# A change to a kernel

A Trainium2 kernel in raw Bass. Each change is traced through the code before it is run; then its result is given, and at the end why.

## The inputs

From the reference program:

~~~python
kernel_name = 'mk_flamingo_gated_d1_seqx_r4_7b8cae'
~~~

The reference program's inputs, by name, type and shape:

~~~text
x: float32 [4, 512, 512]
ctx_1024: float32 [4, 512, 256]
g_xattn: float32 [1]
g_ffn: float32 [1]
L0_xattn_Wq: float32 [128, 256]
L0_xattn_bq: float32 [128]
L0_xattn_Wk: float32 [128, 256]
L0_xattn_bk: float32 [128]
L0_ffn_weight: float32 [512, 512]
L0_ffn_gamma: float32 [512]
L0_ffn_beta: float32 [512]
L0_ffn_ln_weight: float32 [512]
L0_ffn_ln_bias: float32 [512]
~~~

## The kernel

This version passes the check below. Parts that the changes do not touch are left out, as marked.

~~~python
import concourse.bass as bass
from concourse import mybir
from contextlib import ExitStack
def flamingo_block_kernel(nc, x, x_t, ctx_t, g_xattn, g_ffn, wq_t, bq, wk_t, bk,
                          weight_t, gamma, beta, ln_weight, ln_bias_t, out):
    f32 = mybir.dt.float32
    f32r = mybir.dt.float32r
    ALU = mybir.AluOpType
    ACT = mybir.ActivationFunctionType
    AX = mybir.AxisListType
    P = 128
    B, L, N = x.shape
    C = ctx_t.shape[1]
    D = wq_t.shape[1]
    T = L // P
    KN = N // P
    KC = C // P
    EPS = 1e-5
    WARM = 7
    HALF = T // 2
    es = ExitStack()
    with es:
        def sb(name, shape, dt=f32):
            return es.enter_context(nc.sbuf_tensor(name, shape, dt))
        def pb(name, shape):
            return es.enter_context(nc.psum_tensor(name, shape, f32))
        def sem(name):
            return es.enter_context(nc.semaphore(name))
# ... lines 29 to 42 left out
        lnb_col = sb("lnb_col", [P, KN])
        lnb = sb("lnb", [P, KN, P], f32r)
        gates = sb("gates", [P, 2])
        tanh_g = sb("tanh_g", [P, 2])
        w_maxes = sb("w_maxes", [P, KN])
        w_max = sb("w_max", [P, 1])
        w_scale = sb("w_scale", [P, 1])
# ... lines 50 to 55 left out
        x_sb = sb("x_sb", [P, T, N])
# ... lines 57 to 70 left out
        mv1 = sb("mv1", [P, T, 2])
        unread = sb("unread", [P, 2, N])
        neg_mean1 = sb("neg_mean1", [P, T])
        sq_sum1 = sb("sq_sum1", [P, T])
        var1 = sb("var1", [P, T])
        rstd1 = sb("rstd1", [P, T])
        y_scale = sb("y_scale", [P, T])
        y_bias = sb("y_bias", [P, T])
        st2 = sb("st2", [P, T, 6])
        mv2 = sb("mv2", [P, T, 2])
        var2 = sb("var2", [P, T])
        rstd2 = sb("rstd2", [P, T])
        x1 = sb("x1", [P, T, N])
        zw = sb("zw", [P, T, N])
# ... lines 85 to 89 left out
        ps_y = [pb(f"ps_y{i}", [P, L]) for i in range(2)]
# ... lines 91 to 95 left out
        gates_in = sem("gates_in")
# ... lines 97 to 100 left out
        x_in = [sem(f"x_in{t}") for t in range(T)]
        xt_in = [sem(f"xt_in{t}") for t in range(T)]
        out_stored = [sem(f"out_stored{t}") for t in range(T)]
        ident_done = sem("ident_done")
        tanh_done = sem("tanh_done")
# ... lines 106 to 110 left out
        lnb_done = sem("lnb_done")
# ... lines 112 to 136 left out
        mean1_done = sem("mean1_done")
        square1_done = sem("square1_done")
        var1_done = sem("var1_done")
        scale1_done = sem("scale1_done")
        x_biased = sem("x_biased")
        later_zeroed = sem("later_zeroed")
        rstd1_done = sem("rstd1_done")
        ln1_done = sem("ln1_done")
        x1_done = sem("x1_done")
        stat1 = sem("stat1")
        stat2 = sem("stat2")
        rstd2_done = sem("rstd2_done")
        zw_done = sem("zw_done")
        x1b_done = sem("x1b_done")
        out_done = sem("out_done")
        last_out_done = sem("last_out_done")
        last_stored = sem("last_stored")
        STAT2 = 2 * T + 2
        block = es.enter_context(nc.Block())
        score_first = (ps_score[0], ps_score[1], ps_turn[0], ps_turn[1])
        prob_first = (ps_score[0], ps_score[1], ps_ffn[0], ps_y[1])
# ... lines 158 to 160 left out
        half_bank = (ps_ffn[T % 2], ps_score[0])
        def is_first(b):
            return b == 0
        def prob_bank(b, t):
            return (prob_first if is_first(b) else prob_later)[t]
        def score_bank(b, t):
            return score_first[t] if is_first(b) else ps_score[t % 2]
        @block.sync
        def _(sp):
            def load_ctx(b):
                for k in range(KC):
                    sp.dma_start(ctx_sb[:, b, k, :], ctx_t[b, k * P:(k + 1) * P, :]).then_inc(ctx_in[b][k], 16)
            def load_xt(b, t):
                sp.dma_start(xt_raw[:, t, :, :], x_t[b, t, :, :, :]).then_inc(xt_in[t], 16)
            def load_x(b, t):
                sp.dma_start(x_sb[:, t, :], x[b, t * P:(t + 1) * P, :]).then_inc(x_in[t], 16)
            def store(b, t):
                sp.wait_ge(out_done, T * b + t + 1)
                sp.dma_start(out[b, t * P:(t + 1) * P, :], x1[:, t, :]).then_inc(out_stored[t], 16)
            for t in range(T):
                sp.sem_inc(out_stored[t], 16)
            sp.dma_start(wq_sb[:, :, :], wq_t.rearrange("(k p) d -> p k d", p=P)).then_inc(wq_in, 16)
            load_ctx(0)
            sp.dma_start(wk_sb[:, :, :], wk_t.rearrange("(k p) d -> p k d", p=P)).then_inc(wk_in, 16)
            load_ctx(1)
            for b in range(2, B):
                load_ctx(b)
            for t in range(T):
                load_x(0, t)
            for t in range(T):
                load_xt(0, t)
            for k in range(KN):
# ... lines 193 to 196 left out
            def load_next(b, t):
                sp.wait_ge(x1_done, T * b + t + 1)
                load_x(b + 1, t)
                sp.wait_ge(xt_lo_done, T * b + t + 1)
                load_xt(b + 1, t)
# ... lines 202 to 231 left out
        def _(pe):
            def project(b, j):
                if proj_bank[b] is ps_turn:
                    pe.wait_ge(exp_done, T)
                bank = proj_bank[b][j]
                if b == 0 or (b, j) == (1, 0):
                    for k in range(KC):
                        if j == 0:
                            pe.wait_ge(ctx_in[b][k], 16)
                        mm = pe.matmul(bank[:, :], (wq_sb, wk_sb)[j][:, k, :], ctx_sb[:, b, k, :],
                                       start=(k == 0), stop=(k == KC - 1))
                    mm.then_inc(proj_ready, 1)
                    return
                w_hi, w_lo = ((wq_hi, wq_lo), (wk_hi, wk_lo))[j]
                i = b - 1
                pe.wait_ge(w_lo_done, 2)
                pe.wait_ge(ctx_hi_done[i], 1)
                for n, (lhs, rhs) in enumerate(((w_hi, ctx_hi), (w_lo, ctx_hi), (w_hi, ctx_lo))):
                    if n == 2:
                        pe.wait_ge(ctx_lo_done, i + 1)
                    for k in range(KC):
                        mm = pe.matmul(bank[:, :], lhs[:, k, :], rhs[:, i, k, :],
                                       start=(n == 0 and k == 0), stop=(n == 2 and k == KC - 1))
                mm.then_inc(proj_ready, 1)
            def scores(b, t):
                if t == 0:
                    pe.wait_ge(proj_lo, 2 * (b + 1))
                if not is_first(b) and t >= 2:
                    pe.wait_ge(exp_done, T * b + t - 1)
                for i, (lhs, rhs) in enumerate(((q_hi, k_hi), (q_hi, k_lo), (q_lo, k_hi))):
                    mm = pe.matmul(score_bank(b, t)[:, :], lhs[:, b, t * P:(t + 1) * P], rhs[:, b, :],
                                   start=(i == 0), stop=(i == 2))
                mm.then_inc(score_ready, 1)
            def turn(bank, src, ready):
                for k in range(KN):
                    mm = pe.transpose(bank[:, k * P:(k + 1) * P], src[:, k * P:(k + 1) * P], ident[:, :])
                mm.then_inc(ready, 1)
            def turn_prob(b, t):
                pe.wait_ge(prob_done, T * b + t + 1)
                if is_first(b):
                    if t >= 2:
                        pe.wait_ge(proj_lo, (5, 4)[t - 2])
                elif t < 2:
                    pe.wait_ge(exp_done, T * b + t + 3)
                else:
                    pe.wait_ge(x1_done, T * (b - 1) + t + 1)
                turn(prob_bank(b, t), prob[:, t, :], pt_ready)
            def turn_ffn(b, t):
                pe.wait_ge(zw_done, T * b + t + 1)
                turn(ps_turn[t % 2], zw[:, t, :], zt_ready)
            def attend(b, t):
# ... lines 283 to 285 left out
                        pe.wait_ge(pt_lo_done, T * b + 3)
                pe.wait_ge(xt_hi_done, T * b + t + 1)
                if t >= 2:
                    pe.wait_ge(x1_done, T * b + t - 1)
                for i, (lhs, rhs) in enumerate(((xt_hi, pt_hi), (xt_lo, pt_hi), (xt_hi, pt_lo))):
                    if i == 1:
                        pe.wait_ge(xt_lo_done, T * b + t + 1)
# ... lines 293 to 298 left out
            def feed(b, t):
                pe.wait_ge(zt_hi_done, T * b + t + 1)
                pe.wait_ge(ffn_evac, T * b + max(t, 1))
                if is_first(b) and t == 1:
                    pe.wait_ge(scale_done, 1)
                for i, lhs in enumerate((zt_hi, zt_lo)):
                    if i == 1:
                        pe.wait_ge(zt_lo_done, T * b + t + 1)
                    for k in range(KN):
                        mm = pe.matmul(ps_ffn[(t + 1) % 2][:, :], lhs[:, t % 2, k, :], w_sign[:, k, :],
                                       start=(k == 0 and i == 0), stop=(k == KN - 1 and i == 1))
                mm.then_inc(ffn_ready, 1)
            def spread_max():
                pe.wait_ge(wmax_done, KN + 1)
                pe.wait_ge(ffn_evac, 1)
                pe.transpose(ps_ffn[0][:, :P], w_max[:, 0:1].broadcast_to([P, P]), ident[:, :])\
                  .then_inc(max_spread, 1)
            def back(b):
                scores(b + 1, 0)
                attend(b, 1)
                scores(b + 1, 1)
                turn_ffn(b, 0)
                attend(b, 2)
                turn_ffn(b, 1)
                scores(b + 1, 2)
                scores(b + 1, 3)
                if is_first(b):
                    spread_max()
                feed(b, 0)
                attend(b, 3)
                turn_ffn(b, 2)
                turn_prob(b + 1, 0)
                turn_prob(b + 1, 1)
                turn_prob(b + 1, 2)
                feed(b, 1)
                turn_prob(b + 1, 3)
                feed(b, 2)
                turn_ffn(b, 3)
                attend(b + 1, 0)
                feed(b, 3)
# ... lines 339 to 363 left out
            project(0, 0)
            pe.wait_ge(wk_in, 16)
            project(0, 1)
            for t in range(T):
                scores(0, t)
            project(1, 0)
            project(1, 1)
            project(2, 0)
            project(2, 1)
# ... lines 373 to 380 left out
            pe.wait_ge(sign_done, 1)
            pe.wait_ge(lnb_done, 2)
            for k in range(KN):
                mm = pe.matmul(ps_ffn[0][:, :], lnb[:, k, :], w_sign[:, k, :],
# ... lines 385 to 390 left out
        def _(act):
            act.wait_ge(half_done, 1)
            nc.scalar.activation(table_in[:, :], neg_half[:, :], ACT.Tanh).then_inc(table_done, 1)
            act.wait_ge(table_done, 1)
            act.dma_start(bqk[:, 0:1], bq.rearrange("(p a) -> p a", a=1)).then_inc(bias_in, 16)
            act.dma_start(bqk[:, 1:2], bk.rearrange("(p a) -> p a", a=1)).then_inc(bias_in, 16)
            act.dma_start(gates[:, 0:1], g_xattn.rearrange("(a n) -> a n", a=1).broadcast_to([P, 1]))\
               .then_inc(gates_in, 16)
            act.dma_start(gates[:, 1:2], g_ffn.rearrange("(a n) -> a n", a=1).broadcast_to([P, 1]))\
               .then_inc(gates_in, 16)
            act.dma_start(lnb_col[:, :], ln_bias_t[:, :]).then_inc(gates_in, 16)
            def round_qk(b, j):
                dst = (q_hi, k_hi)[j][:, b, :]
                act.wait_ge(proj_ready, 2 * b + j + 1)
                nc.scalar.activation(dst, proj_bank[b][j][:, :], ACT.Identity,
                                     bias=bqk[:, j:j + 1]).then_inc(proj_hi, 1)
            def round_ctx(b):
                for k in range(KC):
                    act.wait_ge(ctx_in[b][k], 16)
                nc.scalar.activation(ctx_hi[:, b - 1, :, :], ctx_sb[:, b, :, :], ACT.Copy)\
                         .then_inc(ctx_hi_done[b - 1], 1)
            def exps(b, t):
                act.wait_ge(max_done, T * b + t + 1)
                nc.scalar.activation(prob[:, t, :], score_bank(b, t)[:, :], ACT.Exp,
                                     bias=neg_max[:, t:t + 1], accum_out=row_sum[:, t:t + 1])\
                         .then_inc(exp_done, 1)
            def normalise(b, t):
                act.wait_ge(inv_done, T * b + t + 1)
                nc.scalar.activation(prob[:, t, :], prob[:, t, :], ACT.Copy,
                                     scale=row_inv[:, t:t + 1]).then_inc(prob_done, 1)
            def split_xt(b, t):
                act.wait_ge(xt_in[t], 16 * (b + 1))
                act.wait_ge(y_ready, T * (b - 1) + t + 1)
                nc.scalar.activation(xt_hi[:, t, :, :], xt_raw[:, t, :, :], ACT.Copy)\
                         .then_inc(xt_hi_done, 1)
            def stats_x(b, t):
                act.wait_ge(x_in[t], 16 * (b + 1))
                nc.scalar.activation(unread[:, 0, :], x_sb[:, t, :], ACT.Copy, scale=-1.0 / N,
                                     accum_out=neg_mean1[:, t:t + 1]).then_inc(mean1_done, 1)
                act.wait_ge(mean1_done, HALF * (b - 1) + t + 1)
                if t > 0:
                    act.wait_ge(square1_done, HALF * (b - 1) + t)
                nc.scalar.activation(unread[:, 1, :], x_sb[:, t, :], ACT.Square, bias=neg_mean1[:, t:t + 1],
                                     accum_out=sq_sum1[:, t:t + 1]).then_inc(square1_done, 1)
            def bias_x(b):
                act.wait_ge(ln1_done, 2 * b + 1)
                for t in range(T):
                    nc.scalar.activation(x_sb[:, t, :], x_sb[:, t, :], ACT.Identity,
                                         bias=y_bias[:, t:t + 1]).then_inc(x_biased, 1)
            def turned_prob_hi(b, t):
                act.wait_ge(pt_ready, T * b + t + 1)
                nc.scalar.activation(pt_hi[:, :, t * P:(t + 1) * P],
                                     prob_bank(b, t)[:, :].rearrange("p (k m) -> p k m", k=KN), ACT.Copy)\
                         .then_inc(pt_hi_done, 1)
            def turned_ffn_hi(b, t):
                act.wait_ge(zt_ready, T * b + t + 1)
                nc.scalar.activation(zt_hi[:, t % 2, :, :],
                                     ps_turn[t % 2][:, :].rearrange("p (k m) -> p k m", k=KN), ACT.Copy)\
                         .then_inc(zt_hi_done, 1)
            def back(b):
                exps(b + 1, 0)
                stats_x(b + 1, 0)
                exps(b + 1, 1)
                normalise(b + 1, 0)
                turned_ffn_hi(b, 0)
                normalise(b + 1, 1)
                turned_ffn_hi(b, 1)
                exps(b + 1, 2)
                exps(b + 1, 3)
                normalise(b + 1, 2)
                normalise(b + 1, 3)
                split_xt(b + 1, 0)
                turned_ffn_hi(b, 2)
                turned_prob_hi(b + 1, 0)
                turned_prob_hi(b + 1, 1)
                turned_prob_hi(b + 1, 2)
                stats_x(b + 1, 1)
                turned_prob_hi(b + 1, 3)
                split_xt(b + 1, 1)
                split_xt(b + 1, 2)
                turned_ffn_hi(b, 3)
                split_xt(b + 1, 3)
                bias_x(b + 1)
            for arrived, w, hi in ((wq_in, wq_sb, wq_hi), (wk_in, wk_sb, wk_hi)):
                act.wait_ge(arrived, 16)
                nc.scalar.activation(hi[:, :, :], w[:, :, :], ACT.Copy).then_inc(w_hi_done, 1)
            act.wait_ge(bias_in, 16 * 2)
            round_qk(0, 0)
            round_qk(0, 1)
            exps(0, 0)
            round_ctx(2)
            exps(0, 1)
            exps(0, 2)
            round_qk(1, 0)
            exps(0, 3)
            act.wait_ge(gates_in, 16 * 3)
            nc.scalar.activation(tanh_g[:, :], gates[:, :], ACT.Tanh).then_inc(tanh_done, 1)
            nc.scalar.activation(lnb[:, :, :P // 2], lnb_col[:, :].unsqueeze(2).broadcast_to([P, KN, P // 2]),
                                 ACT.Copy).then_inc(lnb_done, 1)
            round_qk(1, 1)
            normalise(0, 0)
            normalise(0, 1)
# ... lines 493 to 499 left out
            for k in range(KN):
                act.wait_ge(w_in[k], 16)
            nc.scalar.activation(w_sign[:, :, :], w_raw[:, :, :], ACT.Sign).then_inc(sign_done, 1)
            round_qk(3, 1)
            bias_x(0)
            act.wait_ge(xt_hi_done, HALF)
            for t in range(HALF, T):
                act.wait_ge(xt_in[t], 16)
                nc.scalar.activation(xt_hi[:, t, :, :], xt_raw[:, t, :, :], ACT.Copy).then_inc(xt_hi_done, 1)
            act.wait_ge(rows_in, 48)
            nc.scalar.activation(shift[:, :], shift[:, :], ACT.Copy, scale=tanh_g[:, 1:2])\
                     .then_inc(shift_done, 1)
            act.wait_ge(ffn_ready, 1)
            nc.scalar.activation(shift_h[:, :], ps_ffn[0][:, :], ACT.Copy).then_inc(ffn_evac, 1)
            for b in range(B - 1):
                back(b)
            for t in range(T):
                turned_ffn_hi(B - 1, t)
        @block.vector
        def _(dve):
            def row_max(b, t):
                dve.wait_ge(score_ready, T * b + t + 1)
                nc.vector.tensor_reduce(neg_max[:, t:t + 1], score_bank(b, t)[:, :], AX.X, ALU.max,
                                        negate=True).then_inc(max_done, 1)
            def invert(b, t):
                dve.wait_ge(exp_done, T * b + t + 1)
                nc.vector.reciprocal(row_inv[:, t:t + 1], row_sum[:, t:t + 1]).then_inc(inv_done, 1)
            def rest_qk(b, j):
                dst = (q_lo, k_lo)[j][:, b, :]
                hi = (q_hi, k_hi)[j][:, b, :]
                dve.wait_ge(proj_hi, 2 * b + j + 1)
                nc.vector.scalar_tensor_tensor(out=dst, in0=proj_bank[b][j][:, :], scalar=bqk[:, j:j + 1],
                                               in1=hi.bitcast(f32), op0=ALU.add, op1=ALU.subtract)\
                         .then_inc(proj_lo, 1)
            def round_ctx(b):
                for k in range(KC):
                    dve.wait_ge(ctx_in[b][k], 16)
                nc.vector.tensor_copy(ctx_hi[:, b - 1, :, :], ctx_sb[:, b, :, :]).then_inc(ctx_hi_done[b - 1], 1)
            def stats_x(b, tiles):
                for t in tiles:
                    dve.wait_ge(x_in[t], 16 * (b + 1))
                    nc.vector.bn_stats(st1[:, t, :], x_sb[:, t, :]).then_inc(stat1, 1)
                dve.drain()
                for t in tiles:
                    nc.vector.bn_aggr(mv1[:, t, :], st1[:, t, :]).then_inc(stat1, 1)
            def var_x(b):
                first = is_first(b)
                cols = slice(0 if first else HALF, T)
                if not first:
                    dve.wait_ge(square1_done, HALF * b)
                    nc.vector.tensor_scalar(var1[:, :HALF], sq_sum1[:, :HALF], 1.0 / N, EPS,
                                            ALU.mult, ALU.add).then_inc(var1_done, 1)
                dve.wait_ge(stat1, 2 * T + 2 * HALF * b)
                nc.vector.tensor_scalar(var1[:, cols], mv1[:, cols, 1], EPS, None, ALU.add)\
                         .then_inc(var1_done, 1)
            def scale_x(b):
                first = is_first(b)
                cols = slice(0 if first else HALF, T)
                dve.wait_ge(rstd1_done, b + 1)
                nc.vector.tensor_scalar(y_scale[:, :], rstd1[:, :], tanh_g[:, 0:1], None, ALU.mult)\
                         .then_inc(scale1_done, 1)
                dve.wait_ge(scale1_done, b + 1)
                if not first:
                    nc.vector.tensor_tensor(y_bias[:, :HALF], neg_mean1[:, :HALF], y_scale[:, :HALF],
                                            ALU.mult).then_inc(ln1_done, 1)
                nc.vector.scalar_tensor_tensor(out=y_bias[:, cols], in0=mv1[:, cols, 0], scalar=-1.0,
                                               in1=y_scale[:, cols], op0=ALU.mult, op1=ALU.mult)\
                         .then_inc(ln1_done, 1)
            def add_y(b, t):
                dve.wait_ge(out_stored[t], 16 * (b + 1))
                dve.wait_ge(x_biased, T * b + t + 1)
                dve.wait_ge(y_ready, T * b + t + 1)
                nc.vector.scalar_tensor_tensor(out=x1[:, t, :], in0=ps_y[t % 2][:, :],
                                               scalar=y_scale[:, t:t + 1], in1=x_sb[:, t, :],
                                               op0=ALU.mult, op1=ALU.add).then_inc(x1_done, 1)
            def mean_x1(b, t):
                dve.wait_ge(x1_done, T * b + t + 1)
                nc.vector.bn_stats(st2[:, t, :], x1[:, t, :]).then_inc(stat2, 1)
                dve.drain()
                nc.vector.bn_aggr(mv2[:, t, :], st2[:, t, :]).then_inc(stat2, 1)
            def centre(b, t):
                dve.wait_ge(stat2, STAT2 * b + 2 * t + 2 + t // HALF)
                nc.vector.scalar_tensor_tensor(out=zw[:, t, :], in0=x1[:, t, :], scalar=mv2[:, t, 0:1],
                                               in1=ln_w[:, :], op0=ALU.subtract, op1=ALU.mult)\
                         .then_inc(zw_done, 1)
            def var_both(b, half):
                cols = slice(half * HALF, (half + 1) * HALF)
                nc.vector.tensor_scalar(var2[:, cols], mv2[:, cols, 1], 1.0 + EPS, EPS * EPS,
                                        ALU.mult, ALU.add).then_inc(stat2, 1)
            def turned_prob_lo(b, t):
                dve.wait_ge(pt_hi_done, T * b + t + 1)
                cols = slice(t * P, (t + 1) * P)
                nc.vector.tensor_tensor(pt_lo[:, :, cols], prob_bank(b, t)[:, :].rearrange("p (k m) -> p k m", k=KN),
                                        pt_hi[:, :, cols].bitcast(f32), ALU.subtract).then_inc(pt_lo_done, 1)
            def turned_ffn_lo(b, t):
                dve.wait_ge(zt_hi_done, T * b + t + 1)
                nc.vector.tensor_tensor(zt_lo[:, t % 2, :, :],
                                        ps_turn[t % 2][:, :].rearrange("p (k m) -> p k m", k=KN),
                                        zt_hi[:, t % 2, :, :].bitcast(f32), ALU.subtract).then_inc(zt_lo_done, 1)
            def scale_ffn(b, t):
                dve.wait_ge(ffn_ready, 1 + T * b + t + 1)
                if b == 0 and t == 0:
                    dve.wait_ge(gain_done, 1)
                if t % HALF == 0:
                    dve.wait_ge(rstd2_done, 2 * b + t // HALF + 1)
                if t >= 2:
                    dve.wait_ge(out_done, T * b + t - 1)
                nc.vector.scalar_tensor_tensor(out=ffn[:, t % 2, :], in0=ps_ffn[(t + 1) % 2][:, :],
                                               scalar=rstd2[:, t:t + 1], in1=gain[:, :],
                                               op0=ALU.mult, op1=ALU.mult).then_inc(ffn_evac, 1)
            def back(b):
                row_max(b + 1, 0)
                if is_first(b):
                    weight_max(2)
                else:
                    mean_x1(b, 0)
                    centre(b, 0)
                add_y(b, 1)
                invert(b + 1, 0)
                row_max(b + 1, 1)
                mean_x1(b, 1)
                centre(b, 1)
                invert(b + 1, 1)
                var_both(b, 0)
                if is_first(b):
                    weight_max(3)
                    dve.wait_ge(wmax_done, KN)
                    nc.vector.tensor_reduce(w_max[:, :], w_maxes[:, :], AX.X, ALU.max).then_inc(wmax_done, 1)
                turned_ffn_lo(b, 0)
                add_y(b, 2)
                row_max(b + 1, 2)
                turned_ffn_lo(b, 1)
                row_max(b + 1, 3)
                if is_first(b):
                    dve.wait_ge(max_spread, 1)
                    nc.vector.tensor_reduce(w_scale[:, :], ps_ffn[0][:, :P], AX.X, ALU.max).then_inc(scale_done, 1)
                mean_x1(b, 2)
                invert(b + 1, 2)
                centre(b, 2)
                invert(b + 1, 3)
                stats_x(b + 1, (2,))
                add_y(b, 3)
                mean_x1(b, 3)
                turned_ffn_lo(b, 2)
                scale_ffn(b, 0)
                turned_prob_lo(b + 1, 0)
                centre(b, 3)
                var_both(b, 1)
                turned_prob_lo(b + 1, 1)
                turned_prob_lo(b + 1, 2)
                turned_prob_lo(b + 1, 3)
                stats_x(b + 1, (3,))
                var_x(b + 1)
                scale_ffn(b, 1)
                turned_ffn_lo(b, 3)
                scale_x(b + 1)
                scale_ffn(b, 2)
                add_y(b + 1, 0)
                scale_ffn(b, 3)
            def weight_max(k):
                dve.wait_ge(w_in[k], 16)
                nc.vector.tensor_reduce(w_maxes[:, k:k + 1], w_raw[:, k, :], AX.X, ALU.max,
                                        apply_absolute_value=True).then_inc(wmax_done, 1)
            def last(b):
                mean_x1(b, 0)
                centre(b, 0)
                add_y(b, 1)
                mean_x1(b, 1)
                centre(b, 1)
                var_both(b, 0)
                add_y(b, 2)
                turned_ffn_lo(b, 0)
                mean_x1(b, 2)
                centre(b, 2)
                add_y(b, 3)
                turned_ffn_lo(b, 1)
                mean_x1(b, 3)
                centre(b, 3)
                var_both(b, 1)
                scale_ffn(b, 0)
                turned_ffn_lo(b, 2)
                scale_ffn(b, 1)
# ... lines 682 to 689 left out
                for h, cols in enumerate(halves):
                    dve.wait_ge(ffn_ready, 1 + T * b + t + 1 + h)
                    nc.vector.scalar_tensor_tensor(out=ffn[:, 2, cols], in0=half_bank[h][:, cols],
                                                   scalar=rstd2[:, t:t + 1], in1=gain[:, cols],
                                                   op0=ALU.mult, op1=ALU.mult).then_inc(ffn_evac, 1)
                dve.wait_ge(x1b_done, T * b + t + 1)
                for h, cols in enumerate(halves):
                    dve.wait_ge(ffn_evac, 1 + T * b + t + 1 + h)
                    nc.vector.tensor_tensor(x1[:, t, cols], x1[:, t, cols], ffn[:, 2, cols], ALU.add)\
                             .then_inc(last_out_done, 1)
            nc.vector.memset(q_lo[:, B - 1, :].bitcast(f32), 0.0).then_inc(later_zeroed, 1)
            for j, (w, hi, lo) in enumerate(((wq_sb, wq_hi, wq_lo), (wk_sb, wk_hi, wk_lo))):
                dve.wait_ge(w_hi_done, j + 1)
                nc.vector.tensor_tensor(lo[:, :, :], w[:, :, :], hi[:, :, :].bitcast(f32), ALU.subtract)\
                         .then_inc(w_lo_done, 1)
            dve.wait_ge(bias_in, 16 * 2)
            rest_qk(0, 0)
            rest_qk(0, 1)
            round_ctx(1)
            for t in range(T):
                row_max(0, t)
            round_ctx(3)
            stats_x(0, (0,))
            stats_x(0, (1,))
            stats_x(0, (2,))
            for t in range(3):
                invert(0, t)
            invert(0, 3)
            rest_qk(1, 0)
            rest_qk(1, 1)
            stats_x(0, (3,))
            var_x(0)
            rest_qk(2, 0)
            weight_max(0)
            rest_qk(2, 1)
            for t in range(T):
                turned_prob_lo(0, t)
            dve.wait_ge(tanh_done, 1)
            scale_x(0)
            rest_qk(3, 0)
            rest_qk(3, 1)
            add_y(0, 0)
# ... lines 732 to 739 left out
        def _(pool):
            def split_xt(b, t):
                pool.wait_ge(xt_hi_done, T * b + t + 1)
                nc.gpsimd.tensor_tensor(xt_lo[:, t, :, :], xt_raw[:, t, :, :],
                                        xt_hi[:, t, :, :].bitcast(f32), ALU.subtract).then_inc(xt_lo_done, 1)
            def rest_ctx(b):
                pool.wait_ge(ctx_hi_done[b - 1], 1)
                nc.gpsimd.tensor_tensor(ctx_lo[:, b - 1, :, :], ctx_sb[:, b, :, :],
                                        ctx_hi[:, b - 1, :, :].bitcast(f32), ALU.subtract)\
                         .then_inc(ctx_lo_done, 1)
            def add_shift(b, t):
                pool.wait_ge(zw_done, T * b + t + 1)
                nc.gpsimd.tensor_tensor(x1[:, t, :], x1[:, t, :], shift[:, :], ALU.add).then_inc(x1b_done, 1)
            def add_ffn(b, t):
                pool.wait_ge(ffn_evac, 1 + T * b + t + 1)
                pool.wait_ge(x1b_done, T * b + t + 1)
                nc.gpsimd.tensor_tensor(x1[:, t, :], x1[:, t, :], ffn[:, t % 2, :], ALU.add)\
                         .then_inc(out_done, 1)
            def power1(b):
                pool.wait_ge(var1_done, 2 * b + 1)
                nc.gpsimd.tensor_tensor(rstd1[:, :], var1[:, :], neg_half[:, :], ALU.pow)\
                         .then_inc(rstd1_done, 1)
            def power2(b, half):
                pool.wait_ge(stat2, STAT2 * b + (half + 1) * (2 * HALF + 1))
                cols = slice(half * HALF, (half + 1) * HALF)
                nc.gpsimd.tensor_tensor(rstd2[:, cols], var2[:, cols], neg_half[:, cols], ALU.pow)\
                         .then_inc(rstd2_done, 1)
            def back(b):
                add_shift(b, 0)
                add_shift(b, 1)
                if b > 0:
                    power2(b, 0)
                split_xt(b + 1, 0)
                add_shift(b, 2)
                add_ffn(b, 0)
                add_shift(b, 3)
                power2(b, 1)
                power1(b + 1)
                split_xt(b + 1, 1)
                add_ffn(b, 1)
                split_xt(b + 1, 2)
                add_ffn(b, 2)
                split_xt(b + 1, 3)
                add_ffn(b, 3)
            def last(b):
                add_shift(b, 0)
                add_shift(b, 1)
                power2(b, 0)
                add_shift(b, 2)
                power2(b, 1)
                add_ffn(b, 0)
                add_ffn(b, 1)
                add_shift(b, 3)
            nc.gpsimd.memset(neg_half[:, :], -0.5).then_inc(half_done, 1)
            nc.gpsimd.memset(q_hi[:, B - 1, :].bitcast(f32), 0.0).then_inc(later_zeroed, 1)
            nc.gpsimd.memset(ident[:, :], 0.0).then_inc(ident_done, 1)
            pool.wait_ge(ident_done, 1)
            nc.gpsimd.affine_select(out=ident[:, :], in_=ident[:, :], compare_op=ALU.not_equal, fill=1.0,
                                    base=0, pattern=[[-1, P]], channel_multiplier=1).then_inc(ident_done, 1)
            rest_ctx(1)
            rest_ctx(2)
            pool.wait_ge(lnb_done, 1)
            nc.gpsimd.tensor_tensor(lnb[:, :, P // 2:], lnb_col[:, :].unsqueeze(2).broadcast_to([P, KN, P // 2]),
                                    lnb[:, :, :P // 2].bitcast(f32), ALU.subtract).then_inc(lnb_done, 1)
            rest_ctx(3)
            for t in range(HALF):
                pool.wait_ge(xt_in[t], 16)
                nc.gpsimd.tensor_copy(xt_hi[:, t, :, :], xt_raw[:, t, :, :]).then_inc(xt_hi_done, 1)
                split_xt(0, t)
                if t == 0:
                    pool.wait_ge(half_done, 1)
                    power1(0)
            for t in range(HALF, T):
                split_xt(0, t)
            pool.wait_ge(ffn_evac, 1)
            pool.wait_ge(swap_in, 32)
            nc.gpsimd.tensor_tensor(shift_h[:, :], shift_h[:, :], h_swap[:, :], ALU.add).then_inc(shift_done, 1)
            power2(0, 0)
            pool.wait_ge(scale_done, 1)
            pool.wait_ge(tanh_done, 1)
            nc.gpsimd.tensor_tensor(w_scale[:, :], w_scale[:, :], tanh_g[:, 1:2], ALU.mult)\
                     .then_inc(scale_done, 1)
            pool.wait_ge(rows_in, 48)
            pool.wait_ge(scale_done, 2)
            nc.gpsimd.tensor_tensor(gain[:, :], gain[:, :], w_scale[:, 0:1].broadcast_to([P, N]), ALU.mult)\
                     .then_inc(gain_done, 1)
            pool.wait_ge(gain_done, 1)
            pool.wait_ge(shift_done, 2)
            nc.gpsimd.tensor_tensor(shift_h[:, :], shift_h[:, :], gain[:, :], ALU.mult).then_inc(shift_done, 1)
            pool.wait_ge(shift_done, 3)
            nc.gpsimd.tensor_tensor(shift[:, :], shift[:, :], shift_h[:, :], ALU.add).then_inc(shift_done, 1)
            pool.wait_ge(shift_done, 4)
            for b in range(B - 1):
                back(b)
            last(B - 1)
def kernel(x, ctx_1024, g_xattn, g_ffn, L0_xattn_Wq, L0_xattn_bq, L0_xattn_Wk, L0_xattn_bk,
# ... lines 836 to 841 left out
    B, L, N = x.shape
    P = 128
# ... lines 844 to 862 left out
    for name, a in feeds.items():
        a = _np.ascontiguousarray(a)
        arrays[f"in_{name}_dram"] = a
        args.append(nc.dram_tensor(f"in_{name}_dram", a.shape, _mybir.dt.from_np(a.dtype),
                                   kind="ExternalInput").ap())
    out = nc.dram_tensor("out_dram", (B, L, N), _mybir.dt.from_np(x.dtype), kind="ExternalOutput").ap()
# ... lines 869 to 872 left out
~~~

## The check

Each version is built for the chip and then run in the instruction-level simulator with its race detector on. The run must end, and the outputs must be finite and agree with the reference within bounds. A version can fail by a data race, a semaphore race, a deadlock, NaN or inf, wrong values, a read of memory that it has not written, or a refusal by the build. The simulator fills memory that was never written with NaN and refuses most reads of bytes that still belong to an earlier tile.

## Change 1, to the kernel above

~~~diff
--- before.py
+++ after.py
@@ -43,7 +43,7 @@
         lnb_col = sb("lnb_col", [P, KN])
         lnb = sb("lnb", [P, KN, P], f32r)
         gates = sb("gates", [P, 2])
-        tanh_g = sb("tanh_g", [P, 2])
+        tanh_g = sb("tanh_g", [P, 3])
         w_maxes = sb("w_maxes", [P, KN])
         w_max = sb("w_max", [P, 1])
         w_scale = sb("w_scale", [P, 1])
@@ -75,6 +75,7 @@
         var1 = sb("var1", [P, T])
         rstd1 = sb("rstd1", [P, T])
         y_scale = sb("y_scale", [P, T])
+        y_back = sb("y_back", [P, T])
         y_bias = sb("y_bias", [P, T])
         st2 = sb("st2", [P, T, 6])
         mv2 = sb("mv2", [P, T, 2])
@@ -137,10 +138,11 @@
         mean1_done = sem("mean1_done")
         square1_done = sem("square1_done")
         var1_done = sem("var1_done")
+        power1_done = sem("power1_done")
         scale1_done = sem("scale1_done")
-        x_biased = sem("x_biased")
+        x1_moved = sem("x1_moved")
         later_zeroed = sem("later_zeroed")
-        rstd1_done = sem("rstd1_done")
+        var2_done = sem("var2_done")
         ln1_done = sem("ln1_done")
         x1_done = sem("x1_done")
         stat1 = sem("stat1")
@@ -151,7 +153,7 @@
         out_done = sem("out_done")
         last_out_done = sem("last_out_done")
         last_stored = sem("last_stored")
-        STAT2 = 2 * T + 2
+        STAT2 = 2 * T
         block = es.enter_context(nc.Block())
         score_first = (ps_score[0], ps_score[1], ps_turn[0], ps_turn[1])
         prob_first = (ps_score[0], ps_score[1], ps_ffn[0], ps_y[1])
@@ -183,10 +185,10 @@
             load_ctx(0)
             sp.dma_start(wk_sb[:, :, :], wk_t.rearrange("(k p) d -> p k d", p=P)).then_inc(wk_in, 16)
             load_ctx(1)
+            for t in range(T):
+                load_x(0, t)
             for b in range(2, B):
                 load_ctx(b)
-            for t in range(T):
-                load_x(0, t)
             for t in range(T):
                 load_xt(0, t)
             for k in range(KN):
@@ -274,7 +276,7 @@
                 elif t < 2:
                     pe.wait_ge(exp_done, T * b + t + 3)
                 else:
-                    pe.wait_ge(x1_done, T * (b - 1) + t + 1)
+                    pe.wait_ge(x1_moved, T * (b - 1) + t + 1)
                 turn(prob_bank(b, t), prob[:, t, :], pt_ready)
             def turn_ffn(b, t):
                 pe.wait_ge(zw_done, T * b + t + 1)
@@ -286,7 +288,7 @@
                         pe.wait_ge(pt_lo_done, T * b + 3)
                 pe.wait_ge(xt_hi_done, T * b + t + 1)
                 if t >= 2:
-                    pe.wait_ge(x1_done, T * b + t - 1)
+                    pe.wait_ge(x1_moved, T * b + t - 1)
                 for i, (lhs, rhs) in enumerate(((xt_hi, pt_hi), (xt_lo, pt_hi), (xt_hi, pt_lo))):
                     if i == 1:
                         pe.wait_ge(xt_lo_done, T * b + t + 1)
@@ -364,9 +366,9 @@
             project(0, 0)
             pe.wait_ge(wk_in, 16)
             project(0, 1)
+            project(1, 0)
             for t in range(T):
                 scores(0, t)
-            project(1, 0)
             project(1, 1)
             project(2, 0)
             project(2, 1)
@@ -432,11 +434,12 @@
                     act.wait_ge(square1_done, HALF * (b - 1) + t)
                 nc.scalar.activation(unread[:, 1, :], x_sb[:, t, :], ACT.Square, bias=neg_mean1[:, t:t + 1],
                                      accum_out=sq_sum1[:, t:t + 1]).then_inc(square1_done, 1)
-            def bias_x(b):
-                act.wait_ge(ln1_done, 2 * b + 1)
-                for t in range(T):
-                    nc.scalar.activation(x_sb[:, t, :], x_sb[:, t, :], ACT.Identity,
-                                         bias=y_bias[:, t:t + 1]).then_inc(x_biased, 1)
+            def move_x1(b, t):
+                act.wait_ge(zw_done, T * b + t + 1)
+                act.wait_ge(ln1_done, 2 * (b + 1))
+                act.wait_ge(out_stored[t], 16 * (b + 1))
+                nc.scalar.activation(x1[:, t, :], ps_y[t % 2][:, :], ACT.Identity,
+                                     bias=y_bias[:, t:t + 1]).then_inc(x1_moved, 1)
             def turned_prob_hi(b, t):
                 act.wait_ge(pt_ready, T * b + t + 1)
                 nc.scalar.activation(pt_hi[:, :, t * P:(t + 1) * P],
@@ -448,8 +451,10 @@
                                      ps_turn[t % 2][:, :].rearrange("p (k m) -> p k m", k=KN), ACT.Copy)\
                          .then_inc(zt_hi_done, 1)
             def back(b):
+                move_x1(b, 0)
                 exps(b + 1, 0)
                 stats_x(b + 1, 0)
+                move_x1(b, 1)
                 exps(b + 1, 1)
                 normalise(b + 1, 0)
                 turned_ffn_hi(b, 0)
@@ -457,11 +462,13 @@
                 turned_ffn_hi(b, 1)
                 exps(b + 1, 2)
                 exps(b + 1, 3)
+                move_x1(b, 2)
                 normalise(b + 1, 2)
                 normalise(b + 1, 3)
                 split_xt(b + 1, 0)
                 turned_ffn_hi(b, 2)
                 turned_prob_hi(b + 1, 0)
+                move_x1(b, 3)
                 turned_prob_hi(b + 1, 1)
                 turned_prob_hi(b + 1, 2)
                 stats_x(b + 1, 1)
@@ -470,23 +477,23 @@
                 split_xt(b + 1, 2)
                 turned_ffn_hi(b, 3)
                 split_xt(b + 1, 3)
-                bias_x(b + 1)
             for arrived, w, hi in ((wq_in, wq_sb, wq_hi), (wk_in, wk_sb, wk_hi)):
                 act.wait_ge(arrived, 16)
                 nc.scalar.activation(hi[:, :, :], w[:, :, :], ACT.Copy).then_inc(w_hi_done, 1)
             act.wait_ge(bias_in, 16 * 2)
             round_qk(0, 0)
+            act.wait_ge(gates_in, 16 * 3)
+            nc.scalar.activation(tanh_g[:, 0:2], gates[:, :], ACT.Tanh).then_inc(tanh_done, 1)
+            nc.scalar.activation(tanh_g[:, 2:3], gates[:, 0:1], ACT.Tanh, scale=-1.0).then_inc(tanh_done, 1)
             round_qk(0, 1)
+            nc.scalar.activation(lnb[:, :, :P // 2], lnb_col[:, :].unsqueeze(2).broadcast_to([P, KN, P // 2]),
+                                 ACT.Copy).then_inc(lnb_done, 1)
+            round_qk(1, 0)
+            round_ctx(2)
             exps(0, 0)
-            round_ctx(2)
             exps(0, 1)
             exps(0, 2)
-            round_qk(1, 0)
             exps(0, 3)
-            act.wait_ge(gates_in, 16 * 3)
-            nc.scalar.activation(tanh_g[:, :], gates[:, :], ACT.Tanh).then_inc(tanh_done, 1)
-            nc.scalar.activation(lnb[:, :, :P // 2], lnb_col[:, :].unsqueeze(2).broadcast_to([P, KN, P // 2]),
-                                 ACT.Copy).then_inc(lnb_done, 1)
             round_qk(1, 1)
             normalise(0, 0)
             normalise(0, 1)
@@ -501,7 +508,6 @@
                 act.wait_ge(w_in[k], 16)
             nc.scalar.activation(w_sign[:, :, :], w_raw[:, :, :], ACT.Sign).then_inc(sign_done, 1)
             round_qk(3, 1)
-            bias_x(0)
             act.wait_ge(xt_hi_done, HALF)
             for t in range(HALF, T):
                 act.wait_ge(xt_in[t], 16)
@@ -513,8 +519,14 @@
             nc.scalar.activation(shift_h[:, :], ps_ffn[0][:, :], ACT.Copy).then_inc(ffn_evac, 1)
             for b in range(B - 1):
                 back(b)
-            for t in range(T):
-                turned_ffn_hi(B - 1, t)
+            move_x1(B - 1, 0)
+            move_x1(B - 1, 1)
+            turned_ffn_hi(B - 1, 0)
+            move_x1(B - 1, 2)
+            turned_ffn_hi(B - 1, 1)
+            turned_ffn_hi(B - 1, 2)
+            move_x1(B - 1, 3)
+            turned_ffn_hi(B - 1, 3)
         @block.vector
         def _(dve):
             def row_max(b, t):
@@ -542,50 +554,25 @@
                 dve.drain()
                 for t in tiles:
                     nc.vector.bn_aggr(mv1[:, t, :], st1[:, t, :]).then_inc(stat1, 1)
-            def var_x(b):
-                first = is_first(b)
-                cols = slice(0 if first else HALF, T)
-                if not first:
-                    dve.wait_ge(square1_done, HALF * b)
-                    nc.vector.tensor_scalar(var1[:, :HALF], sq_sum1[:, :HALF], 1.0 / N, EPS,
-                                            ALU.mult, ALU.add).then_inc(var1_done, 1)
-                dve.wait_ge(stat1, 2 * T + 2 * HALF * b)
-                nc.vector.tensor_scalar(var1[:, cols], mv1[:, cols, 1], EPS, None, ALU.add)\
-                         .then_inc(var1_done, 1)
-            def scale_x(b):
-                first = is_first(b)
-                cols = slice(0 if first else HALF, T)
-                dve.wait_ge(rstd1_done, b + 1)
-                nc.vector.tensor_scalar(y_scale[:, :], rstd1[:, :], tanh_g[:, 0:1], None, ALU.mult)\
-                         .then_inc(scale1_done, 1)
-                dve.wait_ge(scale1_done, b + 1)
-                if not first:
-                    nc.vector.tensor_tensor(y_bias[:, :HALF], neg_mean1[:, :HALF], y_scale[:, :HALF],
-                                            ALU.mult).then_inc(ln1_done, 1)
-                nc.vector.scalar_tensor_tensor(out=y_bias[:, cols], in0=mv1[:, cols, 0], scalar=-1.0,
-                                               in1=y_scale[:, cols], op0=ALU.mult, op1=ALU.mult)\
-                         .then_inc(ln1_done, 1)
             def add_y(b, t):
-                dve.wait_ge(out_stored[t], 16 * (b + 1))
-                dve.wait_ge(x_biased, T * b + t + 1)
+                dve.wait_ge(x_in[t], 16 * (b + 1))
+                dve.wait_ge(ln1_done, 2 * (b + 1))
                 dve.wait_ge(y_ready, T * b + t + 1)
-                nc.vector.scalar_tensor_tensor(out=x1[:, t, :], in0=ps_y[t % 2][:, :],
+                nc.vector.scalar_tensor_tensor(out=ps_y[t % 2][:, :], in0=ps_y[t % 2][:, :],
                                                scalar=y_scale[:, t:t + 1], in1=x_sb[:, t, :],
                                                op0=ALU.mult, op1=ALU.add).then_inc(x1_done, 1)
             def mean_x1(b, t):
                 dve.wait_ge(x1_done, T * b + t + 1)
-                nc.vector.bn_stats(st2[:, t, :], x1[:, t, :]).then_inc(stat2, 1)
+                nc.vector.bn_stats(st2[:, t, :], ps_y[t % 2][:, :]).then_inc(stat2, 1)
                 dve.drain()
+                if t % HALF == 0 and b > 0:
+                    dve.wait_ge(var2_done, 2 * b + t // HALF - 1)
                 nc.vector.bn_aggr(mv2[:, t, :], st2[:, t, :]).then_inc(stat2, 1)
             def centre(b, t):
-                dve.wait_ge(stat2, STAT2 * b + 2 * t + 2 + t // HALF)
-                nc.vector.scalar_tensor_tensor(out=zw[:, t, :], in0=x1[:, t, :], scalar=mv2[:, t, 0:1],
+                dve.wait_ge(stat2, STAT2 * b + 2 * t + 2)
+                nc.vector.scalar_tensor_tensor(out=zw[:, t, :], in0=ps_y[t % 2][:, :], scalar=mv2[:, t, 0:1],
                                                in1=ln_w[:, :], op0=ALU.subtract, op1=ALU.mult)\
                          .then_inc(zw_done, 1)
-            def var_both(b, half):
-                cols = slice(half * HALF, (half + 1) * HALF)
-                nc.vector.tensor_scalar(var2[:, cols], mv2[:, cols, 1], 1.0 + EPS, EPS * EPS,
-                                        ALU.mult, ALU.add).then_inc(stat2, 1)
             def turned_prob_lo(b, t):
                 dve.wait_ge(pt_hi_done, T * b + t + 1)
                 cols = slice(t * P, (t + 1) * P)
@@ -620,7 +607,6 @@
                 mean_x1(b, 1)
                 centre(b, 1)
                 invert(b + 1, 1)
-                var_both(b, 0)
                 if is_first(b):
                     weight_max(3)
                     dve.wait_ge(wmax_done, KN)
@@ -640,19 +626,16 @@
                 stats_x(b + 1, (2,))
                 add_y(b, 3)
                 mean_x1(b, 3)
+                centre(b, 3)
                 turned_ffn_lo(b, 2)
                 scale_ffn(b, 0)
                 turned_prob_lo(b + 1, 0)
-                centre(b, 3)
-                var_both(b, 1)
                 turned_prob_lo(b + 1, 1)
                 turned_prob_lo(b + 1, 2)
                 turned_prob_lo(b + 1, 3)
                 stats_x(b + 1, (3,))
-                var_x(b + 1)
                 scale_ffn(b, 1)
                 turned_ffn_lo(b, 3)
-                scale_x(b + 1)
                 scale_ffn(b, 2)
                 add_y(b + 1, 0)
                 scale_ffn(b, 3)
@@ -666,7 +649,6 @@
                 add_y(b, 1)
                 mean_x1(b, 1)
                 centre(b, 1)
-                var_both(b, 0)
                 add_y(b, 2)
                 turned_ffn_lo(b, 0)
                 mean_x1(b, 2)
@@ -675,7 +657,6 @@
                 turned_ffn_lo(b, 1)
                 mean_x1(b, 3)
                 centre(b, 3)
-                var_both(b, 1)
                 scale_ffn(b, 0)
                 turned_ffn_lo(b, 2)
                 scale_ffn(b, 1)
@@ -703,29 +684,26 @@
                 nc.vector.tensor_tensor(lo[:, :, :], w[:, :, :], hi[:, :, :].bitcast(f32), ALU.subtract)\
                          .then_inc(w_lo_done, 1)
             dve.wait_ge(bias_in, 16 * 2)
+            round_ctx(1)
             rest_qk(0, 0)
+            stats_x(0, (0,))
             rest_qk(0, 1)
-            round_ctx(1)
+            stats_x(0, (1,))
             for t in range(T):
                 row_max(0, t)
-            round_ctx(3)
-            stats_x(0, (0,))
-            stats_x(0, (1,))
             stats_x(0, (2,))
             for t in range(3):
                 invert(0, t)
+            round_ctx(3)
             invert(0, 3)
             rest_qk(1, 0)
             rest_qk(1, 1)
             stats_x(0, (3,))
-            var_x(0)
             rest_qk(2, 0)
             weight_max(0)
             rest_qk(2, 1)
             for t in range(T):
                 turned_prob_lo(0, t)
-            dve.wait_ge(tanh_done, 1)
-            scale_x(0)
             rest_qk(3, 0)
             rest_qk(3, 1)
             add_y(0, 0)
@@ -748,20 +726,45 @@
                                         ctx_hi[:, b - 1, :, :].bitcast(f32), ALU.subtract)\
                          .then_inc(ctx_lo_done, 1)
             def add_shift(b, t):
-                pool.wait_ge(zw_done, T * b + t + 1)
+                pool.wait_ge(x1_moved, T * b + t + 1)
                 nc.gpsimd.tensor_tensor(x1[:, t, :], x1[:, t, :], shift[:, :], ALU.add).then_inc(x1b_done, 1)
             def add_ffn(b, t):
                 pool.wait_ge(ffn_evac, 1 + T * b + t + 1)
                 pool.wait_ge(x1b_done, T * b + t + 1)
                 nc.gpsimd.tensor_tensor(x1[:, t, :], x1[:, t, :], ffn[:, t % 2, :], ALU.add)\
                          .then_inc(out_done, 1)
-            def power1(b):
+            def scale_x(b):
+                first = is_first(b)
+                cols = slice(0 if first else HALF, T)
+                if not first:
+                    pool.wait_ge(square1_done, HALF * b)
+                    nc.gpsimd.tensor_scalar(var1[:, :HALF], sq_sum1[:, :HALF], 1.0 / N, EPS,
+                                            ALU.mult, ALU.add).then_inc(var1_done, 1)
+                pool.wait_ge(stat1, 2 * T + 2 * HALF * b)
+                nc.gpsimd.tensor_scalar(var1[:, cols], mv1[:, cols, 1], 1.0, EPS, ALU.mult, ALU.add)\
+                         .then_inc(var1_done, 1)
                 pool.wait_ge(var1_done, 2 * b + 1)
                 nc.gpsimd.tensor_tensor(rstd1[:, :], var1[:, :], neg_half[:, :], ALU.pow)\
-                         .then_inc(rstd1_done, 1)
+                         .then_inc(power1_done, 1)
+                pool.wait_ge(power1_done, b + 1)
+                if not first:
+                    pool.wait_ge(x1_moved, T * b)
+                nc.gpsimd.tensor_tensor(y_scale[:, :], rstd1[:, :], tanh_g[:, 0:1].broadcast_to([P, T]),
+                                        ALU.mult).then_inc(ln1_done, 1)
+                nc.gpsimd.tensor_tensor(y_back[:, :], rstd1[:, :], tanh_g[:, 2:3].broadcast_to([P, T]),
+                                        ALU.mult).then_inc(scale1_done, 1)
+                pool.wait_ge(scale1_done, 2 * b + 1)
+                if not first:
+                    nc.gpsimd.tensor_tensor(y_bias[:, :HALF], neg_mean1[:, :HALF], y_scale[:, :HALF], ALU.mult)\
+                             .then_inc(scale1_done, 1)
+                nc.gpsimd.tensor_tensor(y_bias[:, cols], mv1[:, cols, 0], y_back[:, cols], ALU.mult)\
+                         .then_inc(ln1_done, 1)
             def power2(b, half):
-                pool.wait_ge(stat2, STAT2 * b + (half + 1) * (2 * HALF + 1))
+                pool.wait_ge(stat2, STAT2 * b + (half + 1) * 2 * HALF)
                 cols = slice(half * HALF, (half + 1) * HALF)
+                nc.gpsimd.tensor_scalar(var2[:, cols], mv2[:, cols, 1], 1.0 + EPS, EPS * EPS,
+                                        ALU.mult, ALU.add).then_inc(var2_done, 1)
+                pool.wait_ge(var2_done, 2 * b + half + 1)
                 nc.gpsimd.tensor_tensor(rstd2[:, cols], var2[:, cols], neg_half[:, cols], ALU.pow)\
                          .then_inc(rstd2_done, 1)
             def back(b):
@@ -774,7 +777,7 @@
                 add_ffn(b, 0)
                 add_shift(b, 3)
                 power2(b, 1)
-                power1(b + 1)
+                scale_x(b + 1)
                 split_xt(b + 1, 1)
                 add_ffn(b, 1)
                 split_xt(b + 1, 2)
@@ -808,7 +811,8 @@
                 split_xt(0, t)
                 if t == 0:
                     pool.wait_ge(half_done, 1)
-                    power1(0)
+                    pool.wait_ge(tanh_done, 2)
+                    scale_x(0)
             for t in range(HALF, T):
                 split_xt(0, t)
             pool.wait_ge(ffn_evac, 1)
@@ -816,7 +820,7 @@
             nc.gpsimd.tensor_tensor(shift_h[:, :], shift_h[:, :], h_swap[:, :], ALU.add).then_inc(shift_done, 1)
             power2(0, 0)
             pool.wait_ge(scale_done, 1)
-            pool.wait_ge(tanh_done, 1)
+            pool.wait_ge(tanh_done, 2)
             nc.gpsimd.tensor_tensor(w_scale[:, :], w_scale[:, :], tanh_g[:, 1:2], ALU.mult)\
                      .then_inc(scale_done, 1)
             pool.wait_ge(rows_in, 48)
~~~

### Trace

1. Hunks in the diff's order.
 - `tanh_g` widens to [P, 3]; `y_back` [P, T] is new.
 - `power1_done`, `x1_moved`, `var2_done` are new; `x_biased`, `rstd1_done` go; `STAT2` becomes `2 * T`.
 - SP: x loads move ahead of ctx 2 and 3.
 - PE: `turn_prob` and `attend` wait on `x1_moved`; `project(1, 0)` moves before the scores.
 - ACT: `bias_x` is replaced by `move_x1` (ps_y to x1); two tanh instructions; the prologue is reordered; the tail is rewritten.
 - DVE: `var_x`, `scale_x`, `var_both` go; `add_y` writes ps_y in place; `mean_x1` and `centre` read ps_y; `bn_aggr` gains a `var2_done` wait; the prologue is reordered.
 - Pool: `add_shift` waits on `x1_moved`; `scale_x` replaces `power1`; `power2` computes var2; `tanh_done` waits become 2.

2. New buffers. `tanh_g[:, 0:2]` is written from `gates`, and `tanh_g[:, 2:3]` with scale -1.0, each adding 1 to `tanh_done`. Pool waits for 2 before `scale_x(0)`. `y_back` is written in `scale_x` before its read. The growth is 20 bytes per partition.

3. SP order. The moved loads carry no wait, and each has its own semaphore, so only arrival time changes.

4. Is a ps_y bank rewritten before `move_x1` has read it? `attend(b, 2)` waits for `x1_moved` 4b+1, so move (b,0) is over; `attend(b, 3)` waits for 4b+2. `turn_prob(b+1, 2)` waits for 4b+3, and `turn_prob(b+1, 3)` for 4b+4. Part of `attend` is left out, but PE issues `attend(b+1, 0)` after these. The bank stays ordered.

5. Do ACT and DVE collide in one ps_y bank? `move_x1` waits for `zw_done` 4b+t+1, which comes from `centre`, the last DVE read of that tile. The next `add_y` on the bank needs `y_ready`, thus an `attend` behind `x1_moved`. The collision rule is met. The DVE output to ps_y is fp32, and its one PSUM tensor input is `in0`; the other input is in SBUF. That is legal by the PSUM access table.

6. x1 ownership. `move_x1` waits for `out_stored[t]` at 16(b+1), thus the store of b-1. `add_shift` then waits for 4b+t+1. `centre` no longer reads x1, so dropping the `zw_done` wait on Pool loses nothing.

7. `project(1, 0)` before the scores: can `if proj_bank[b] is ps_turn: pe.wait_ge(exp_done, T)` block it? `proj_bank` is left out. `turn_prob` makes the first ps_y[1] use wait for `proj_lo` 4 and the ps_ffn[0] use for 5, which suggests project (1,1) in ps_y and (2,0) in ps_ffn. That points away from ps_turn for b=1, though the line itself is unseen. ACT consumes `proj_ready` 3 before `exps(0, 0)`, and PE supplies it before the scores, so those two orders agree.

8. stat2. Each tile adds 2, so a batch adds 8. `centre` waits for 8b+2t+2, and `power2` for 8b+4 and 8b+8. The `bn_aggr` guard at b=1, t=0 waits for `var2_done` 1 (power2(0,0)), and t=2 waits for 2 (power2(0,1)). For b=3 the values are 5 and 6. All are supplied by earlier Pool work.

9. Pool `scale_x(0)`. The `stat1` wait is 8, supplied by DVE's four tiles. var1 adds 1 and the wait is 1. pow adds 1 to `power1_done` and the wait is 1. `y_scale` makes `ln1_done` 1. `y_back` makes `scale1_done` 1. The wait `pool.wait_ge(scale1_done, 2 * b + 1)` is 1 and passes. With `first` true the `y_bias[:, :HALF]` instruction is skipped, and the last one makes `ln1_done` 2. At the end `scale1_done` is 1.

10. Pool `scale_x(1)`, in `back(0)`. `square1_done` 2 and `stat1` 12 are supplied by ACT stats (1,0),(1,1) and DVE stats (1,2),(1,3). var1 adds 2, total 3, against wait 3. `power1_done` is 2 against 2. `x1_moved` 4 comes from `move_x1(0, 3)`, which ACT reaches before its `stats_x(1, 1)`. `y_scale` makes `ln1_done` 3. `y_back` makes `scale1_done` 1+1 = 2. The wait is 2·1+1 = 3.

11. Can something else bring it to 3? The other increment is on `y_bias[:, :HALF]`, printed after the wait on the same Pool queue. The old DVE `scale_x` that added to it is deleted, and no other printed line adds to `scale1_done`. Some engine lines are left out, but none of those in the diff's context touches it. The third increment therefore stands behind the wait that needs it.

12. Consequence. Pool stops there, so `split_xt(1, 1)` and `add_ffn(0, 1)` never run, and `ln1_done` never reaches 4. DVE `scale_ffn(0, 2)` needs `out_done` 1, not 2, and proceeds; `add_y(1, 0)` waits for `ln1_done` 4 for ever. SP's store of tile (0,1) also waits for ever. B is 4, since `rest_qk(3, ...)` runs, so batch 1 is always reached.

13. Other places, briefly. `y_scale` and `y_bias` rewrites sit behind `x1_moved` 4b, so their readers are over. `neg_mean1` is rewritten after x_in, which follows `x1_done`, which follows `ln1_done` of the earlier batch. The ACT tail order, with moves 0 and 1 ahead of `turned_ffn_hi(3, 0)`, matches DVE's `last`.

14. Weighing. The short count at `scale1_done` in batch 1 holds on every schedule: 2 available, 3 required. The `proj_bank` doubt rests on an unseen line and would be a lesser possibility. No race was found ahead of the stall. The forecast is a hang in `scale_x(1)` on Pool.

Verdict before the run: it deadlocks (chance of passing: 3 in 100).

### Result

The version deadlocked.

~~~text
DeadlockException: Deadlock detected!
simulate(): machine quiescent with 38 timeline(s) still parked — deadlock:
  core 0 I-103: parked on SemWait { wait: SyncWait { sync_type: semaphore, id: 181, ant_name: Some("out_done"), wait_mode: sem_ge_imm, wait_value: Some(2), wait_reg: None }, receive_overhead_ns: 0 }
  core 0 I-1056: parked on SemWait { wait: SyncWait { sync_type: semaphore, id: 179, ant_name: Some("zw_done"), wait_mode: sem_ge_imm, wait_value: Some(5), wait_reg: None }, receive_overhead_ns: 4 }
  core 0 I-1391: parked on SemWait { wait: SyncWait { sync_type: semaphore, id: 174, ant_name: Some("ln1_done"), wait_mode: sem_ge_imm, wait_value: Some(4), wait_reg: None }, receive_overhead_ns: 11 }
  core 0 I-1738: parked on SemWait { wait: SyncWait { sync_type: semaphore, id: 170, ant_name: Some("scale1_done"), wait_mode: sem_ge_imm, wait_value: Some(3), wait_reg: None }, receive_overhead_ns: 35 }
  core 0 I-476: parked on SemWait { wait: SyncWait { sync_type: semaphore, id: 165, ant_name: Some("xt_lo_done"), wait_mode: sem_ge_imm, wait_value: Some(6), wait_reg: None }, receive_overhead_ns: 29 }
[cut]
~~~

## Trying a fix

Steps 10 and 11 found this fault. The message's `scale1_done` 3 is Pool's wait in `scale_x(1)`; `ln1_done` 4 is DVE's `add_y(1, 0)`, and `zw_done` 5 is ACT's `move_x1(1, 0)`, both behind it. The wait has to count through `y_back`: 1, 2, 4, 6.

~~~diff
--- before.py
+++ after.py
@@ -754,5 +754,5 @@
                 nc.gpsimd.tensor_tensor(y_back[:, :], rstd1[:, :], tanh_g[:, 2:3].broadcast_to([P, T]),
                                         ALU.mult).then_inc(scale1_done, 1)
-                pool.wait_ge(scale1_done, 2 * b + 1)
+                pool.wait_ge(scale1_done, max(2 * b, 1))
                 if not first:
                     nc.gpsimd.tensor_tensor(y_bias[:, :HALF], neg_mean1[:, :HALF], y_scale[:, :HALF], ALU.mult)\
~~~

Batch 0 adds one to `scale1_done` and each later batch two, so `y_back` brings it to exactly 1, 2, 4 and 6; the half-width `y_bias` increment follows the wait on the same queue. `power1_done`, `var1_done` and `ln1_done` counts agree with their waits in all four batches. No buffer grows. The remaining risk is that batches 1 to 3 never ran past this point, and parts of PE and SP are left out. Chance of passing: 86 in 100.

The patched version passed the check.

The run ends and passes, so the waits 1, 2, 4 and 6 are met in all four batches and no second fault shows; the patched version was not run on a chip. The patch cures the fault. Pool still waits for `y_back`, the last increment before the wait, and no overlap or part of the change is given up. The other printed waits of `scale_x` need no mending.

## Why change 1 failed

The deciding rule is the code's arithmetic: a wait cannot be met by an increment issued behind it on the same queue. Before the change, DVE's `scale_x` gave one increment in every batch, the skipped first-batch instruction counted elsewhere, and the wait was `b + 1`. A chip would hang too (not run), as the hang page of the Trainium skill lists unsatisfiable waits among the causes.

The trace in hindsight. The forecast was right, and steps 10 and 11 decided it. Step 12 foretold the stalls of `add_y(1, 0)` and of the store of tile (0,1), both in the message. Step 7 rested on the left-out `proj_bank`, and step 4 partly on the left-out part of `attend`. The failing run got past the early projections and reached batch 1, and the patched version keeps that order and passes, so the doubt of step 7 is settled for the check. Step 13 found no second fault, and the patched version's run showed none.

To carry over. When a semaphore gains an increment that the first batch skips, tabulate the count at each wait for batches 0, 1 and 2, leaving out every increment that is issued after that wait on the same queue.
